# A change to a kernel

A Trainium2 kernel in Tile for eight cores. Each change is traced through the code before it is run; then its result is given, and at the end why.

## The inputs

From the reference program:

~~~python
kernel_name = 'mk_decoder_preln_d1_seqx_r4_0e44dd'
~~~

The reference program's inputs, by name, type and shape, before any split over the cores:

~~~text
x: bfloat16 [4, 512, 256]
ctx_768: bfloat16 [4, 512, 192]
L0_attn_Wq: bfloat16 [256, 256]
L0_attn_Wk: bfloat16 [256, 256]
L0_attn_Wv: bfloat16 [256, 256]
L0_attn_Wo: bfloat16 [256, 256]
L0_attn_bo: bfloat16 [256]
L0_xattn_Wq: bfloat16 [256, 256]
L0_xattn_bq: bfloat16 [256]
L0_xattn_Wkv: bfloat16 [192, 512]
L0_xattn_bkv: bfloat16 [512]
L0_xattn_Wo: bfloat16 [256, 256]
L0_xattn_bo: bfloat16 [256]
L0_ffn_gate_weight: bfloat16 [8, 256]
L0_ffn_ln_gamma: bfloat16 [256]
L0_ffn_ln_beta: bfloat16 [256]
L0_ffn_wi: bfloat16 [8, 256, 1024]
L0_ffn_wo: bfloat16 [8, 1024, 256]
L0_ffn_conf_w1: bfloat16 [128, 256]
L0_ffn_conf_b1: bfloat16 [128]
L0_ffn_conf_w2: bfloat16 [1, 128]
L0_ffn_conf_b2: bfloat16 [1]
L0_ffn_comp_w: bfloat16 [1, 256]
L0_ffn_comp_b: bfloat16 [1]
~~~

## The kernel

This version passes the check below. Parts that the changes do not touch are left out, as marked.

~~~python
import numpy as np
import ml_dtypes
import concourse.bass as bass
import concourse.tile as tile
from concourse import mybir
BF = mybir.dt.bfloat16
F32 = mybir.dt.float32
F16 = mybir.dt.float16
I32 = mybir.dt.int32
U32 = mybir.dt.uint32
ALU = mybir.AluOpType
ACTF = mybir.ActivationFunctionType
AX = mybir.AxisListType
NH = 16
EPS = 1e-5
NB = 11
# ... lines 17 to 22 left out
def host_tables():
# ... lines 24 to 32 left out
    tk = np.zeros((128, 2, 2, 256))
# ... lines 34 to 36 left out
    th, mb = [], []
    for h in range(2):
        tq = np.zeros((128, 2, 2, 128))
        mbh = np.zeros((128, 2, 512))
        for u in range(2):
            pq = 2 * (128 * u + i) + h
            ang = f[:, None] * pq[None, :]
            tq[:, u, 0], tq[:, u, 1] = np.cos(ang), np.sin(ang) * sgn[:, None]
# ... lines 45 to 51 stand in the diff
    mh = (d[:, None] // 16 == np.arange(8)[None, :]).astype(np.float32)
    e8 = np.tile(np.arange(8)[None, :], (128, 1))
    tc0 = np.concatenate(
        [np.eye(128), tri, np.ones((128, 128)), mh, 8.0 - e8, np.tile(np.arange(160)[None, :], (128, 1))], axis=1
    ).astype(bf)
    tk = tk.reshape(128, 2, 512).transpose(1, 0, 2).astype(bf)
    coef = np.zeros((8, 128, 16), np.float32)
# ... lines 59 to 63 left out
def kernel(tc, ins, outs):
# ... lines 65 to 76 left out
    ):
        cache = {}
        def t(name, shape, dt=BF):
            if name not in cache:
                cache[name] = sb.tile(shape, dt, name=name)
            return cache[name]
        def psc(shape=(128, 1024), dt=F32):
            return ps.tile(list(shape), dt, name="sc", tag="sc")
        def pm(shape, dt=F32):
            return ps.tile(shape, dt, name="m", tag="m")
        def po(shape, dt=F32):
            return ps.tile(shape, dt, name="o", tag="o")
        xs = t("xs", [128, 2, 2, 256])
        xv = ins["x"][0].rearrange("(u j two) d -> j u (two d)", u=2, two=2)
        nc.sync.dma_start(out=xs[:, 0].rearrange("p a d -> p (a d)"), in_=xv[:, 0])
        wqkv = t("wqkv", [128, 3, 2, 256])
# ... lines 93 to 117 stand in the diff
        nc.vector.memset(cx[:, :, 192:256], 0.0)
        nc.vector.memset(wkv[64:128, 1, :], 0.0)
        nc.sync.dma_start(out=cx[:, :, 0:192], in_=ins["ctx_768"][0].rearrange("(k p) d -> p k d", p=128))
# ... lines 121 to 123 left out
        for i, n in enumerate(["L0_attn_Wo", "L0_xattn_Wq", "L0_xattn_Wo"]):
            nc.sync.dma_start(out=w3[:, i], in_=ins[n][:, :].rearrange("(k p) d -> p k d", p=128))
        bob = t("bob", [128, 2, 256])
        xo = t("xo", [128, 2, 256])
# ... lines 128 to 150 left out
        epsb = t("epsb", [128, 2], F32)
# ... lines 152 to 158 left out
        Ph = [t(f"Ph{u}", [128, 2, 8, 128]) for u in range(2)]
        V = t("V", [128, 4, NH, 17])
        V2 = t("V2", [128, 4, NH, 17])
# ... lines 162 to 164 left out
        wsw = t("wsw", [128, 2, 2, 256])
        mhf = t("mhf", [128, 8], F32)
        def swap_weights(i, cp_):
            s4 = wqkv[:, i].rearrange("p k (a two) -> p k a two", two=2)
            d4 = wsw[:, i].rearrange("p k (a two) -> p k a two", two=2)
            cp_(d4[:, :, :, 0], s4[:, :, :, 1])
            cp_(d4[:, :, :, 1], s4[:, :, :, 0])
        def ln_stats(srcs, nm):
            n = len(srcs)
            st = t("st" + nm, [128, n, 6], F32)
            mv = t("mv" + nm, [128, n, 2], F32)
            for i, s in enumerate(srcs):
                nc.vector.bn_stats(out=st[:, i], in_=s)
                nc.vector.bn_aggr(out=mv[:, i], in_=st[:, i])
            rs = t("rs" + nm, [128, n], F32)
            nc.scalar.activation(rs[:], mv[:, :, 1], ACTF.Ln, bias=epsb[:, 0:1])
            nc.scalar.activation(rs[:], rs[:], ACTF.Exp, scale=-0.5)
            return mv, rs
        def mask8(eng, dst, src, hs=range(8)):
            h0, h1 = hs[0], hs[-1] + 1
# ... lines 185 to 193 left out
            for h in hs:
                if eng == "s":
                    nc.scalar.activation(dst[:, h], src, ACTF.Copy, scale=mhf[:, h : h + 1])
                else:
                    nc.gpsimd.tensor_scalar(
                        out=dst[:, h], in0=src, scalar1=mhf[:, h : h + 1], scalar2=1.0, op0=ALU.mult, op1=ALU.mult
                    )
        xnT = t("xnT", [128, 2, 4, 2, 64])
        QTm = t("QTm", [128, 2, 2, 8, 128])
# ... lines 203 to 339 stand in the diff
            for hd in range(NH):
                ct, h = hd // 8, hd % 8
                sp = pm([128, 512])
                if a == 0:
                    nc.tensor.matmul(sp[:], lhsT=QTm[:, u, ct, h, :], rhs=KT[:, ct, :], start=True, stop=True)
                else:
                    nc.tensor.matmul(sp[:], lhsT=Q2m[:, u, ct, h, :], rhs=K2T[:, ct, :], start=True, stop=True)
# ... lines 347 to 354 left out
                pp = xnT[:, 0].rearrange("p a b j -> p (a b j)")
                nc.scalar.activation(pp, ss[:], ACTF.Exp, scale=0.25, bias=mx[:])
                tp = pm([128, 4, 128], BF)
                for kt in range(4):
                    nc.tensor.transpose(tp[:, kt], pp[:, kt * 128 : (kt + 1) * 128], ident)
                pT = xnT[:, 1].rearrange("p a b j -> p a (b j)")
                nc.vector.tensor_copy(pT, tp[:])
# ... lines 362 to 380 stand in the diff
            nc.vector.tensor_tensor(out=res_out, in0=yp[:], in1=res_in, op=ALU.add)
        x2 = t("x2", [128, 2, 256], F32)
        x2b = t("x2b", [128, 2, 256], F32)
        x3 = t("x3", [128, 2, 256], F32)
# ... lines 385 to 402 stand in the diff
                    nc.tensor.matmul(
                        qp[:, ct], lhsT=w3[:, 1, k, ct * 128 : (ct + 1) * 128], rhs=xT[:, k], start=(k == 0), stop=(k == 1)
                    )
            q2 = wk.tile([128, 2, 128], BF, name="q2")
            for ct in range(2):
# ... lines 408 to 414 left out
        def ln34(u):
            st = t(f"st3{u}", [128, 6], F32)
            mv = t(f"mv3{u}", [128, 2], F32)
            nc.vector.bn_stats(out=st[:], in_=x3[:, u])
            nc.vector.bn_aggr(out=mv[:], in_=st[:])
            rs = t(f"rs3{u}", [128, 4], F32)
            nc.scalar.activation(rs[:, 0:1], mv[:, 1:2], ACTF.Ln, scale=1.0 + EPS, bias=epsb[:, 1:2])
# ... lines 422 to 432 stand in the diff
            )
            nc.gpsimd.tensor_tensor(out=resid[:, u], in0=x3[:, u], in1=xr[:], op=ALU.add)
        gwg = t("gwg", [128, 2, 8])
        gwb = t("gwb", [128, 2, 8])
# ... lines 437 to 452 stand in the diff
            nc.vector.tensor_reduce(out=m[:, 0:1], in_=lp[:], axis=AX.X, op=ALU.max)
            v = t(f"gv{u}", [128, 8], F32)
            nc.vector.scalar_tensor_tensor(out=v[:], in0=lp[:], scalar=m[:, 0:1], in1=w8, op0=ALU.is_equal, op1=ALU.mult)
            mv = t(f"gmv{u}", [128, 1], F32)
            nc.vector.tensor_reduce(out=mv[:], in_=v[:], axis=AX.X, op=ALU.max)
# ... lines 458 to 465 stand in the diff
            nc.vector.reciprocal(th[:, 1], th[:, 1])
            sm = t(f"sm{u}", [128, 1], F32)
            nc.vector.scalar_tensor_tensor(
                out=th[:, 0], in0=th[:, 0], scalar=1.0, in1=th[:, 1], op0=ALU.add, op1=ALU.mult, accum_out=sm[:]
            )
            nc.vector.reciprocal(wgt[:, u : u + 1], sm[:])
        def route(u):
            oh = ohc[:, 8 * u : 8 * u + 8]
            rk = pm([128, 2, 8])
            nc.tensor.matmul(rk[:, 0], lhsT=tri, rhs=oh, start=True, stop=True)
            nc.tensor.matmul(rk[:, 1], lhsT=ones, rhs=oh, start=True, stop=True)
            P = t(f"Pm{u}", [128, 384])
# ... lines 478 to 491 left out
        def gather(u, P, s0, s1, XT):
            gp = pm([128, 2, s1 - s0])
            for k in range(2):
                nc.tensor.matmul(gp[:, k], lhsT=z[:, u, k * 128 : (k + 1) * 128], rhs=P[:, s0:s1], start=True, stop=True)
            n = s1 - s0
            for a0 in range(0, n, 128):
                a1 = min(n, a0 + 128)
                for k in range(2):
                    nc.vector.tensor_scalar(
                        out=XT[:, k, s0 + a0 : s0 + a1],
                        in0=gp[:, k, a0:a1],
                        scalar1=colT[:, k : k + 1],
                        scalar2=colT[:, 2 + k : 3 + k],
                        op0=ALU.mult,
                        op1=ALU.add,
# ... lines 507 to 521 stand in the diff
                nc.vector.tensor_scalar(
# ... lines 523 to 535 stand in the diff
            nc.vector.tensor_scalar(out=P[:, 256:384], in0=iotaX, scalar1=r[:, 3:4], scalar2=None, op0=ALU.is_equal)
        def flat(ap, pat):
            return ap.rearrange(pat)
        alias = {
            (0, 0): flat(Q2m[:, 0], "p a h q -> p (a h q)"),
            (0, 1): flat(Q2m[:, 1], "p a h q -> p (a h q)"),
# ... lines 542 to 552 left out
        def spare_weights(u):
            xidi = t(f"xidi{u}", [128, 3], I32)
            for k in range(3):
                s = spare(u, 0, k)
                if u == 0:
                    ev = nc.values_load(xidi[0:1, k : k + 1], engines=(mybir.EngineType.SP,), min_val=0, max_val=7)
                    nc.sync.dma_start(out=wix[:, k], in_=wi[:, bass.ds(ev, 1)].rearrange("p o k i -> p (o k) i"))
                else:
                    ev = nc.values_load(xidi[0:1, k : k + 1], engines=(mybir.EngineType.DVE,), min_val=0, max_val=7)
                    for h in range(2):
                        nc.vector.tensor_copy(s[h], wi[:, bass.ds(ev, 1), h].rearrange("p o i -> p (o i)"))
            for k in range(3):
                s = spare(u, 1, k)
                ev = nc.values_load(xidi[0:1, k : k + 1], engines=(mybir.EngineType.Pool,), min_val=0, max_val=7)
                for h in range(2):
                    nc.gpsimd.tensor_copy(s[h], wo[:, bass.ds(ev, 1), 4 * h : 4 * h + 4].rearrange("p o i d -> p (o i d)"))
        def w_up(u, b, k, i):
            if b < 8:
                return wi[:, b, k, i * 128 : (i + 1) * 128]
            return spare(u, 0, b - 8)[k][:, i * 128 : (i + 1) * 128]
        def w_down(u, b, i):
# ... lines 574 to 633 stand in the diff
            nc.vector.tensor_scalar(out=lt[:], in0=rflat, scalar1=1e25, scalar2=None, op0=ALU.is_lt)
            sf = t("sf", [128, 64], F32)
            cnt = t("cnt", [128, 1], F32)
            nc.vector.scalar_tensor_tensor(
                out=sf[:], in0=rflat, scalar=1e-30, in1=lt[:], op0=ALU.is_gt, op1=ALU.mult, accum_out=cnt[:]
            )
            nc.vector.tensor_copy(ohc[:, 16:17], cnt[:])
# ... lines 641 to 645 left out
        def exchange_onehots():
            with tc.collective(replica_groups=ALLC, shared_outs=[ohall[:]], sems=1) as cc:
                (recv,) = cc.sems
                cc.remote_dma_broadcast_einops(ohall[:], ohc[:], remote_sem=recv, repeat="R p f -> S p R f")
                cc.wait_inc(recv, 16, acquire=[ohall[:]])
        def capacity():
# ... lines 652 to 660 left out
            for u in range(2):
# ... lines 662 to 665 left out
                for i, (l, r) in enumerate(seq):
                    nc.tensor.matmul(rg[:, u], lhsT=l, rhs=r, start=(i == 0), stop=(i == len(seq) - 1))
            for u in range(2):
                kk = wk.tile([128, 8], F32, name="kk")
                nc.vector.tensor_scalar(out=kk[:], in0=rg[:, u], scalar1=511.5, scalar2=None, op0=ALU.is_lt)
# ... lines 671 to 677 stand in the diff
                nc.tensor.matmul(cp[:], lhsT=PT[:, g], rhs=Y[:, g], start=(g == 0), stop=(g == 2))
            nc.vector.scalar_tensor_tensor(
                out=fin[:, u], in0=cp[:], scalar=keep[:, u : u + 1], in1=resid[:, u], op0=ALU.mult, op1=ALU.add
            )
        def output(u):
            with tc.collective(replica_groups=ALLC, shared_outs=[every[u]], sems=1) as cc:
                (recv,) = cc.sems
                cc.remote_dma_broadcast_einops(every[u], fin[:, u], remote_sem=recv, repeat="R p f -> S p R f")
                cc.wait_inc(recv, 16, acquire=[every[u]])
            ev_ = every[u].rearrange("p (b two) d -> p b two d", two=2)
            if u == 0:
                nc.sync.dma_start(out=ov[u], in_=ev_)
# ... lines 690 to 740 stand in the diff
                nc.gpsimd.tensor_copy(bvb[:, k], colT[:, 24 + k : 25 + k].to_broadcast([128, 128]))
            bp = pm([128, 256])
            for k in range(2):
                nc.tensor.matmul(bp[:], lhsT=bvb[:, k], rhs=w3[:, 2, k], start=(k == 0), stop=(k == 1))
            nc.vector.tensor_tensor(out=bo2[:], in0=bp[:], in1=bob[:, 1], op=ALU.add)
        def gate_setup():
            for k in range(2):
                nc.gpsimd.tensor_scalar(
                    out=gwg[:, k], in0=colT[:, 8 + 8 * k : 16 + 8 * k], scalar1=colT[:, k : k + 1], scalar2=1.0, op0=ALU.mult, op1=ALU.mult
# ... lines 750 to 776 stand in the diff
        tot = t("tot", [1, 1], F32)
        nc.vector.tensor_reduce(out=tot[:], in_=pc[0:1, :], axis=AX.X, op=ALU.add)
        flag = t("flag", [1, 1], I32)
        nc.vector.tensor_copy(flag[:], tot[:])
        rv = nc.values_load(flag[0:1, 0:1], min_val=0, max_val=65536)
        with tc.If(rv < 65536):
# ... lines 783 to 794 stand in the diff
~~~

## The check

Each version is built for the chip and then run in the instruction-level simulator with its race detector on. The run must end, and the outputs must be finite and agree with the reference within bounds. A version can fail by a data race, a semaphore race, a deadlock, NaN or inf, wrong values, a read of memory that it has not written, or a refusal by the build. The simulator fills memory that was never written with NaN and refuses most reads of bytes that still belong to an earlier tile. Tile gives a tile its slot at its first write; tiles of one tag take their slots in the order in which the code first writes them, while other ready work may be reordered; a deadlock over slots is found when the kernel is built. The race detector takes semaphore waits and drains, with what follows from them, as order. Queue order serves between TensorE's matmuls and transposes, except in the row-tile case below; on another engine it does not order a compute instruction's write after an earlier compute instruction's read, whatever the distance. It also counts as data races, when nothing orders them, two engines on one PSUM bank and 32-partition quadrant, reads included; two matmuls from different row tiles of one tiling mode into one bank and quadrant; and two Pool instructions in which different Q7 cores both read or both write the same 16 partitions, the cores being counted from each operand's start partition. A wait on an engine's compute instruction covers its earlier compute instructions. Most reads of SBUF or PSUM bytes last written under another tensor's name are refused, padding included.

## Change 1, to the kernel above

~~~diff
--- before.py
+++ after.py
@@ -45,7 +45,9 @@
             mbh[:, u] = np.where(posk[None, :] <= pq[:, None], 0.0, -1e30)
         md = (posk[0:128, None] <= (2 * j64 + h)[None, :]).astype(np.float32)
         trip = (2 * i[:, None] + 1 - h < 2 * i[None, :] + h).astype(np.float32)
-        th.append(np.concatenate([tq.reshape(128, 512), md, trip], axis=1))
+        sel = np.zeros((128, 2, 128))
+        sel[:, h] = np.eye(128)
+        th.append(np.concatenate([sel.reshape(128, 256), tq.reshape(128, 512), md, trip], axis=1))
         mb.append(mbh)
     th = np.stack(th).astype(bf)
     tri = (i[:, None] < i[None, :]).astype(np.float32)
@@ -93,25 +95,23 @@
         wq_v = [ins[n][:, :].rearrange("(k p) d -> p k d", p=128) for n in ["L0_attn_Wq", "L0_attn_Wk", "L0_attn_Wv"]]
         c0 = t("c0", [128, 560])
         nc.scalar.dma_start(out=c0[:], in_=tc0_d[:, :])
-        nc.sync.dma_start(out=wqkv[:, 0], in_=wq_v[0])
-        nc.scalar.dma_start(out=wqkv[:, 1], in_=wq_v[1])
+        nc.scalar.dma_start(out=wqkv[:, 0], in_=wq_v[0])
         nc.scalar.preload_act_table_set("natural_log_exp_and_others")
-        with tc.high_priority():
-            pidp = nc.tensor.partition_id()
-            hp_ = nc.tensor.snap(pidp % 2)
         pid = nc.sync.partition_id()
         hh = nc.sync.snap(pid % 2)
         ident, tri, ones = c0[:, 0:128], c0[:, 128:256], c0[:, 256:384]
         mh, w8 = c0[:, 384:392], c0[:, 392:400]
         iota32, iotaX = c0[:, 400:432], c0[:, 432:560]
-        ch = t("ch", [128, 704])
+        ch = t("ch", [128, 960])
         nc.sync.dma_start(out=ch[:], in_=th_d[bass.ds(hh, 1)].rearrange("o p w -> (o p) w"))
-        tabq = ch[:, 0:512].rearrange("p (u s q) -> p u s q", u=2, s=2)
-        mdiag, trip = ch[:, 512:576], ch[:, 576:704]
+        sel = ch[:, 0:256].rearrange("p (i j) -> p i j", i=2)
+        tabq = ch[:, 256:768].rearrange("p (u s q) -> p u s q", u=2, s=2)
+        mdiag, trip = ch[:, 768:832], ch[:, 832:960]
         tabk = t("tabk", [128, 2, 2, 256])
+        nc.sync.dma_start(out=wqkv[:, 1], in_=wq_v[1])
+        nc.sync.dma_start(out=xs[:, 1].rearrange("p a d -> p (a d)"), in_=xv[:, 1])
         nc.sync.dma_start(out=tabk[:, 0].rearrange("p s q -> p (s q)"), in_=tk_d[0])
         nc.sync.dma_start(out=wqkv[:, 2], in_=wq_v[2])
-        nc.sync.dma_start(out=xs[:, 1].rearrange("p a d -> p (a d)"), in_=xv[:, 1])
         nc.sync.dma_start(out=tabk[:, 1].rearrange("p s q -> p (s q)"), in_=tk_d[1])
         cx = t("cx", [128, 4, 256])
         wkv = t("wkv", [128, 2, 512])
@@ -203,137 +203,167 @@
         Q2m = t("Q2m", [128, 2, 2, 8, 128])
         KT = t("KT", [128, 2, 512])
         K2T = t("K2T", [128, 2, 512])
-        def stage1q(u):
-            if u == 0:
-                nc.gpsimd.tensor_copy(mhf[:], mh)
-                swap_weights(0, nc.gpsimd.tensor_copy)
-                swap_weights(1, nc.gpsimd.tensor_copy)
-            xn = wk.tile([128, 2, 256], BF, name="xn")
+        xq = t("xq", [128, 2, 2, 128])
+        xn = t("xn", [128, 2, 2, 256])
+        qr = t("qr", [128, 2, 2, 128])
+        def s1_stats(u):
+            st = t(f"st1{u}", [128, 2, 6], F32)
+            mv = t(f"mv1{u}", [128, 2, 2], F32)
             for i in range(2):
-                mv1, rs1 = ln_stats([xs[:, u, i]], f"1{u}{i}")
+                nc.vector.bn_stats(out=st[:, i], in_=xs[:, u, i])
+            for i in range(2):
+                nc.vector.bn_aggr(out=mv[:, i], in_=st[:, i])
+            rs = t(f"rs1{u}", [128, 2], F32)
+            nc.scalar.activation(rs[:], mv[:, :, 1], ACTF.Ln, bias=epsb[:, 0:1])
+            nc.scalar.activation(rs[:], rs[:], ACTF.Exp, scale=-0.5)
+            return mv, rs
+        def s1_norm(u, mv, rs):
+            for i in range(2):
                 nc.vector.tensor_scalar(
-                    out=xn[:, i], in0=xs[:, u, i], scalar1=mv1[:, 0, 0:1], scalar2=rs1[:, 0:1], op0=ALU.subtract, op1=ALU.mult
+                    out=xn[:, u, i], in0=xs[:, u, i], scalar1=mv[:, i, 0:1], scalar2=rs[:, i : i + 1], op0=ALU.subtract, op1=ALU.mult
                 )
+        def s1_transpose(u):
+            sp = po([128, 2, 128])
+            for k in range(2):
+                for i in range(2):
+                    nc.tensor.matmul(sp[:, k], lhsT=xn[:, u, i, k * 128 : (k + 1) * 128], rhs=sel[:, i], start=(i == 0), stop=(i == 1))
+            nc.scalar.copy(xq[:, u], sp[:])
+            for i in range(2):
                 pt = pm([128, 2, 128], BF)
                 for k in range(2):
-                    nc.tensor.transpose(pt[:, k], xn[:, i, k * 128 : (k + 1) * 128], ident)
-                ev = nc.vector.tensor_copy if (u, i) == (0, 1) else nc.scalar.copy
-                ev(xnT[:, :, 2 * u : 2 * u + 2, i, :], pt[:].rearrange("p k (a j) -> p k a j", a=2))
-            qp = pm([128, 2, 2, 128])
+                    nc.tensor.transpose(pt[:, k], xn[:, u, i, k * 128 : (k + 1) * 128], ident)
+                nc.scalar.copy(xnT[:, :, 2 * u : 2 * u + 2, i, :], pt[:].rearrange("p k (a j) -> p k a j", a=2))
+        def s1_qproj(u):
+            qp = po([128, 2, 2, 128])
             for ct in range(2):
                 for s in range(2):
                     w = wqkv[:, 0] if s == 0 else wsw[:, 0]
                     for k in range(2):
                         nc.tensor.matmul(
-                            qp[:, ct, s],
-                            lhsT=w[:, k, ct * 128 : (ct + 1) * 128],
-                            rhs=xnT[:, k, 2 * u : 2 * u + 2, bass.ds(hp_, 1), :],
-                            start=(k == 0),
-                            stop=(k == 1),
+                            qp[:, ct, s], lhsT=w[:, k, ct * 128 : (ct + 1) * 128], rhs=xq[:, u, k], start=(k == 0), stop=(k == 1)
                         )
+            return qp
+        def s1_qrope(u, qp):
             tq = wk.tile([128, 2, 2, 128], BF, name="tq")
             nc.vector.tensor_tensor(
                 out=tq[:], in0=qp[:], in1=tabq[:, u, None].to_broadcast([128, 2, 2, 128]), op=ALU.mult
             )
-            qr = wk.tile([128, 2, 128], BF, name="qr")
-            nc.vector.tensor_tensor(out=qr[:], in0=tq[:, :, 0], in1=tq[:, :, 1], op=ALU.add)
-            if u == 0:
-                mask8("s", QTm[:, u, 0], qr[:, 0], range(5, 8))
-                mask8("v", QTm[:, u, 0], qr[:, 0], range(0, 5))
-                mask8("g", QTm[:, u, 1], qr[:, 1], range(4, 8))
-                mask8("v", QTm[:, u, 1], qr[:, 1], range(0, 4))
-            else:
-                mask8("v", QTm[:, u, 0], qr[:, 0])
-                mask8("g", QTm[:, u, 1], qr[:, 1])
-        def stage1kv(u):
-            for ct in range(2):
-                kp = pm([128, 2, 256])
-                for s in range(2):
-                    w = wqkv[:, 1] if s == 0 else wsw[:, 1]
-                    for k in range(2):
-                        nc.tensor.matmul(
-                            kp[:, s],
-                            lhsT=w[:, k, ct * 128 : (ct + 1) * 128],
-                            rhs=xnT[:, k, 2 * u : 2 * u + 2],
-                            start=(k == 0),
-                            stop=(k == 1),
-                        )
-                tk = wk.tile([128, 2, 256], BF, name="tk")
-                nc.vector.tensor_tensor(out=tk[:], in0=kp[:], in1=tabk[:, u], op=ALU.mult)
-                nc.vector.tensor_tensor(out=KT[:, ct, 256 * u : 256 * u + 256], in0=tk[:, 0], in1=tk[:, 1], op=ALU.add)
+            nc.vector.tensor_tensor(out=qr[:, u], in0=tq[:, :, 0], in1=tq[:, :, 1], op=ALU.add)
+        def s1_kproj(u, ct, kp):
+            for s in range(2):
+                w = wqkv[:, 1] if s == 0 else wsw[:, 1]
+                for k in range(2):
+                    nc.tensor.matmul(
+                        kp[:, s],
+                        lhsT=w[:, k, ct * 128 : (ct + 1) * 128],
+                        rhs=xnT[:, k, 2 * u : 2 * u + 2],
+                        start=(k == 0),
+                        stop=(k == 1),
+                    )
+        def s1_krope(u, ct, kp):
+            tk = wk.tile([128, 2, 256], BF, name="tk")
+            nc.vector.tensor_tensor(out=tk[:], in0=kp, in1=tabk[:, u], op=ALU.mult)
+            nc.vector.tensor_tensor(out=KT[:, ct, 256 * u : 256 * u + 256], in0=tk[:, 0], in1=tk[:, 1], op=ALU.add)
+        def s1_v(u):
             vp = pm([128, 2, 256])
             for j in range(2):
-                kt = 2 * u + j
                 for k in range(2):
-                    nc.tensor.matmul(
-                        vp[:, j], lhsT=xnT[:, k, kt], rhs=wqkv[:, 2, k], start=(k == 0), stop=(k == 1)
-                    )
+                    nc.tensor.matmul(vp[:, j], lhsT=xnT[:, k, 2 * u + j], rhs=wqkv[:, 2, k], start=(k == 0), stop=(k == 1))
             nc.scalar.copy(V[:, 2 * u : 2 * u + 2, :, 0:16], vp[:].rearrange("p j (h d) -> p j h d", d=16))
+        def g_kv1():
+            ks = [pm([128, 2, 256])]
+            s1_kproj(1, 0, ks[0])
+            yield
+            s1_krope(1, 0, ks[0][:])
+            ks.append(pm([128, 2, 256]))
+            s1_kproj(1, 1, ks[1])
+            yield
+            s1_krope(1, 1, ks[1][:])
+            s1_v(1)
         Pb = t("Pb", [128, 4, 8, 128])
         pcount = [0]
         rcs = t("rcs", [128, 2, 2, NH], F32)
-        def attn_fast(a, u):
-            O = po([128, NH, 17])
-            Vt = V if a == 0 else V2
+        def make_chunks(a, u):
             if a == 0:
                 kts = [[0]] if u == 0 else [[0, 1], [2]]
-                chunks = [[(ct, kt, 0)] for g in kts for ct in range(2) for kt in g]
-                chunks.append([(0, 2 * u + 1, 64), (1, 2 * u + 1, 64)])
+                cs = [[(ct, kt, 0)] for g in kts for ct in range(2) for kt in g]
+                cs.append([(0, 2 * u + 1, 64), (1, 2 * u + 1, 64)])
             else:
-                chunks = [[(ct, kt, 0)] for ct in range(2) for kt in range(4)]
-            state = {"first": True, "n": 0}
-            total = sum(len(c) for c in chunks) * 8
-            def scores(ch_):
-                sc = psc()
-                n = 0
-                for ct, kt, q0 in ch_:
-                    w = 128 - q0
-                    ks = slice(kt * 128, (kt + 1) * 128)
-                    K, Q = (KT, QTm) if a == 0 else (K2T, Q2m)
-                    hw = 512 // w
-                    for h0 in range(0, 8, hw):
-                        hn = min(8, hw)
-                        nc.tensor.matmul(
-                            sc[:, n : n + hn * w], lhsT=K[:, ct, ks], rhs=Q[:, u, ct, h0 : h0 + hn, q0:128], start=True, stop=True
-                        )
-                        n += hn * w
-                return sc
-            def expo(ch_, sc):
-                if ch_[0][2] == 0:
-                    P = Pb[:, pcount[0] % 4]
-                    pcount[0] += 1
-                    nc.scalar.activation(P.rearrange("p h q -> p (h q)"), sc[:], ACTF.Exp, scale=0.25)
-                    if a == 0 and ch_[0][1] == 2 * u:
-                        v = P[:, :, 0:64]
-                        nc.vector.tensor_tensor(
-                            out=v, in0=v, in1=mdiag[:, None, :].to_broadcast([128, 8, 64]), op=ALU.mult
-                        )
-                    return [P]
-                P = Ph[u]
-                v = P[:].rearrange("p c h q -> p (c h) q")[:, :, 64:128]
-                nc.scalar.activation(v, sc[:].rearrange("p (c q) -> p c q", q=64), ACTF.Exp, scale=0.25)
-                nc.vector.tensor_tensor(out=v, in0=v, in1=mdiag[:, None, :].to_broadcast([128, 16, 64]), op=ALU.mult)
-                return [P[:, 0], P[:, 1]]
-            def pv(ch_, Ps):
-                for (ct, kt, q0), P in zip(ch_, Ps):
-                    for h in range(8):
-                        state["n"] += 1
-                        nc.tensor.matmul(
-                            O[:, ct * 8 + h, :],
-                            lhsT=P[:, h, :],
-                            rhs=Vt[:, kt, ct * 8 + h, :],
-                            start=state["first"],
-                            stop=state["n"] == total,
-                            skip_group_check=True,
-                        )
-                        state["first"] = False
+                cs = [[(ct, kt, 0)] for ct in range(2) for kt in range(4)]
+            ph = {"a": a, "u": u, "total": sum(len(c) for c in cs) * 8, "n": 0, "O": None}
+            return [(ph, c, i == len(cs) - 1) for i, c in enumerate(cs)]
+        def scores(chunk):
+            ph, c, _ = chunk
+            a, u = ph["a"], ph["u"]
+            sc = psc()
+            n = 0
+            for ct, kt, q0 in c:
+                w = 128 - q0
+                K, Q = (KT, QTm) if a == 0 else (K2T, Q2m)
+                hw = 512 // w
+                for h0 in range(0, 8, hw):
+                    hn = min(8, hw)
+                    nc.tensor.matmul(
+                        sc[:, n : n + hn * w],
+                        lhsT=K[:, ct, kt * 128 : (kt + 1) * 128],
+                        rhs=Q[:, u, ct, h0 : h0 + hn, q0:128],
+                        start=True,
+                        stop=True,
+                    )
+                    n += hn * w
+            return sc
+        def expo(chunk, sc):
+            ph, c, _ = chunk
+            u = ph["u"]
+            if c[0][2] == 0:
+                P = Pb[:, pcount[0] % 4]
+                pcount[0] += 1
+                nc.scalar.activation(P.rearrange("p h q -> p (h q)"), sc[:], ACTF.Exp, scale=0.25)
+                return [P], (P[:, :, 0:64] if ph["a"] == 0 and c[0][1] == 2 * u else None)
+            P = Ph[u]
+            v = P[:].rearrange("p c h q -> p (c h) q")[:, :, 64:128]
+            nc.scalar.activation(v, sc[:].rearrange("p (c q) -> p c q", q=64), ACTF.Exp, scale=0.25)
+            return [P[:, 0], P[:, 1]], v
+        def cut(v):
+            if v is not None:
+                n = v.shape[1]
+                nc.vector.tensor_tensor(out=v, in0=v, in1=mdiag[:, None, :].to_broadcast([128, n, 64]), op=ALU.mult)
+        def pv(chunk, Ps):
+            ph, c, _ = chunk
+            if ph["O"] is None:
+                ph["O"] = po([128, NH, 17])
+            Vt = V if ph["a"] == 0 else V2
+            for (ct, kt, q0), P in zip(c, Ps):
+                for h in range(8):
+                    ph["n"] += 1
+                    nc.tensor.matmul(
+                        ph["O"][:, ct * 8 + h, :],
+                        lhsT=P[:, h, :],
+                        rhs=Vt[:, kt, ct * 8 + h, :],
+                        start=ph["n"] == 1,
+                        stop=ph["n"] == ph["total"],
+                        skip_group_check=True,
+                    )
+        def attention(chunks, sides):
+            active, pending = [], []
             scs = [scores(chunks[0]), scores(chunks[1])]
             for i, c in enumerate(chunks):
-                Ps = expo(c, scs[i])
+                Ps, v = expo(c, scs[i])
+                active += [f() for f in sides.get(i, [])]
+                active = [g for g in active if next(g, StopIteration) is not StopIteration]
                 if i + 2 < len(chunks):
                     scs.append(scores(chunks[i + 2]))
-                pv(c, Ps)
-            return O
+                cut(v)
+                pending.append((c, Ps))
+                keep_last = v is not None and not c[2]
+                while len(pending) > (1 if keep_last else 0):
+                    pv(*pending.pop(0))
+            for g in active:
+                for _ in g:
+                    pass
+        def run(g):
+            for _ in g:
+                pass
         def attn_slow(a, u, mbt):
             O = po([128, NH, 17])
             Vt = V if a == 0 else V2
@@ -362,19 +392,24 @@
                 for kt in range(4):
                     nc.tensor.matmul(O[:, hd, :], lhsT=pT[:, kt], rhs=Vt[:, kt, hd, :], start=(kt == 0), stop=(kt == 3))
             return O
-        def normalise(a, u, O, wo_i, res_in, res_out):
+        def g_norm(a, u, getO, wo_i, res_in, res_out):
+            if a == 1:
+                nc.gpsimd.tensor_tensor(out=x2b[:, u], in0=x2[:, u], in1=bo2[:], op=ALU.add)
+            O = getO()
             rc = rcs[:, a, u]
             nc.vector.reciprocal(rc, O[:, :, 16])
             cxh = wk.tile([128, NH, 16], BF, name="cxh")
             nc.vector.tensor_tensor(
                 out=cxh[:], in0=O[:, :, 0:16], in1=rc[:, :, None].to_broadcast([128, NH, 16]), op=ALU.mult
             )
+            yield
             pt = pm([128, 2, 128], BF)
             cf2 = cxh[:].rearrange("p h d -> p (h d)")
             for k in range(2):
                 nc.tensor.transpose(pt[:, k], cf2[:, k * 128 : (k + 1) * 128], ident)
             cT = wk.tile([128, 2, 128], BF, name="cT")
             nc.vector.tensor_copy(cT[:], pt[:])
+            yield
             yp = pm([128, 256])
             for k in range(2):
                 nc.tensor.matmul(yp[:], lhsT=cT[:, k], rhs=w3[:, wo_i, k], start=(k == 0), stop=(k == 1))
@@ -385,18 +420,20 @@
         xb = t("xb", [128, 2, 256], F32)
         colT = t("colT", [128, 26], F32)
         bo2 = t("bo2", [128, 256], F32)
-        def q2_proj(u):
+        def g_q2(u):
             mv, rs = ln_stats([x2[:, u]], f"2{u}")
+            yield
             xn2 = wk.tile([128, 256], BF, name="xn2")
             nc.vector.tensor_scalar(
                 out=xn2[:], in0=x2[:, u], scalar1=mv[:, 0, 0:1], scalar2=rs[:, 0:1], op0=ALU.subtract, op1=ALU.mult
             )
-            nc.gpsimd.tensor_tensor(out=x2b[:, u], in0=x2[:, u], in1=bo2[:], op=ALU.add)
+            yield
             pt = pm([128, 2, 128], BF)
             for k in range(2):
                 nc.tensor.transpose(pt[:, k], xn2[:, k * 128 : (k + 1) * 128], ident)
             xT = wk.tile([128, 2, 128], BF, name="xT")
             nc.vector.tensor_copy(xT[:], pt[:])
+            yield
             qp = pm([128, 2, 128])
             for ct in range(2):
                 for k in range(2):
@@ -422,11 +459,13 @@
             nc.scalar.activation(rs[:, 1:2], rs[:, 0:1], ACTF.Exp, scale=-0.5)
             nc.scalar.activation(rs[:, 2:3], mv[:, 1:2], ACTF.Ln, bias=epsb[:, 0:1])
             last = nc.scalar.activation(rs[:, 3:4], rs[:, 2:3], ACTF.Exp, scale=-0.5)
+            yield
             nc.vector.tensor_scalar(
                 out=z[:, u], in0=x3[:, u], scalar1=mv[:, 0:1], scalar2=rs[:, 1:2], op0=ALU.subtract, op1=ALU.mult
             )
             return mv, rs, last
-        def residual(u, mv, rs):
+        def residual(u):
+            mv, rs = fr[u][0:2]
             xr = wk.tile([128, 256], F32, name="xr", bufs=1)
             nc.vector.tensor_scalar(
                 out=xr[:], in0=x3[:, u], scalar1=mv[:, 0:1], scalar2=rs[:, 3:4], op0=ALU.subtract, op1=ALU.mult
@@ -437,16 +476,18 @@
         bbc = t("bbc", [128, 2, 128])
         ohc = t("ohc", [128, 17])
         wgt = t("wgt", [128, 2], F32)
-        def gating(u):
+        def g_gating(u):
             oh = ohc[:, 8 * u : 8 * u + 8]
-            lp = pm([128, 8])
-            for k in range(2):
-                nc.tensor.matmul(lp[:], lhsT=bbc[:, k], rhs=gwb[:, k], start=(k == 0), stop=False)
+            yield
             pt = pm([128, 2, 128], BF)
             for k in range(2):
                 nc.tensor.transpose(pt[:, k], z[:, u, k * 128 : (k + 1) * 128], ident)
             zT = wk.tile([128, 2, 128], BF, name="zT")
             nc.vector.tensor_copy(zT[:], pt[:])
+            yield
+            lp = pm([128, 8])
+            for k in range(2):
+                nc.tensor.matmul(lp[:], lhsT=bbc[:, k], rhs=gwb[:, k], start=(k == 0), stop=False)
             for k in range(2):
                 nc.tensor.matmul(lp[:], lhsT=zT[:, k], rhs=gwg[:, k], start=False, stop=(k == 1))
             m = t(f"gm{u}", [128, 2], F32)
@@ -458,8 +499,10 @@
             nc.vector.tensor_scalar(out=oh, in0=v[:], scalar1=mv[:, 0:1], scalar2=None, op0=ALU.is_equal)
             lg = t(f"lg{u}", [128, 8], F32)
             nc.vector.tensor_scalar(out=lg[:], in0=lp[:], scalar1=m[:, 0:1], scalar2=None, op0=ALU.subtract)
-            return lg
-        def weight(u, lg):
+            lgs[u] = lg
+        lgs = {}
+        def weight(u):
+            lg = lgs[u]
             th = t(f"th{u}", [128, 2, 8], F32)
             nc.scalar.activation(th[:, 0], lg[:], ACTF.Tanh, scale=0.5)
             nc.gpsimd.tensor_scalar(out=th[:, 1], in0=th[:, 0], scalar1=-1.0, scalar2=1.0, op0=ALU.mult, op1=ALU.add)
@@ -507,15 +550,18 @@
                     )
         zer = t("zer", [128, 8], F32)
         nc.gpsimd.memset(zer[:], 0.0)
-        def extras(u, rk, r, P):
+        def g_extras(u, rk, r, P):
             oh = ohc[:, 8 * u : 8 * u + 8]
             xe = t(f"xe{u}", [128, 4, 8], F32)
             nE = xe[:, 3]
             nc.vector.tensor_copy(nE, rk[:, 1])
+            nc.vector.tensor_scalar(out=r[:, 2:3], in0=r[:, 0:1], scalar1=31.5, scalar2=-1000.0, op0=ALU.is_lt, op1=ALU.mult)
             nc.vector.tensor_scalar(out=xe[:, 0], in0=nE, scalar1=32.5, scalar2=None, op0=ALU.is_gt)
+            yield
             nc.vector.scalar_tensor_tensor(out=xe[:, 0], in0=nE, scalar=64.5, in1=xe[:, 0], op0=ALU.is_gt, op1=ALU.add)
             nc.vector.scalar_tensor_tensor(out=xe[:, 0], in0=nE, scalar=96.5, in1=xe[:, 0], op0=ALU.is_gt, op1=ALU.add)
             nc.vector.tensor_tensor_scan(out=xe[:, 1], data0=xe[:, 0], data1=zer[:], initial=0.0, op0=ALU.add, op1=ALU.add)
+            yield
             xid = t(f"xid{u}", [128, 4], F32)
             tmp8 = t(f"tmp8{u}", [128, 3, 8], F32)
             for k in range(3):
@@ -523,13 +569,13 @@
                     out=tmp8[:, k], in0=xe[:, 1], scalar1=float(k) + 0.5, scalar2=None, op0=ALU.is_lt, op1=ALU.add, accum_out=xid[:, k : k + 1]
                 )
             xidi = t(f"xidi{u}", [128, 3], I32)
+            nc.vector.tensor_tensor(out=xe[:, 2], in0=xe[:, 1], in1=xe[:, 0], op=ALU.subtract)
             nc.vector.tensor_scalar(out=xidi[:], in0=xid[:, 0:3], scalar1=7.0, scalar2=None, op0=ALU.min)
-            nc.vector.tensor_tensor(out=xe[:, 2], in0=xe[:, 1], in1=xe[:, 0], op=ALU.subtract)
+            yield
             sc8 = t(f"sc8{u}", [128, 8], F32)
             nc.vector.scalar_tensor_tensor(
                 out=sc8[:], in0=xe[:, 2], scalar=32.0, in1=oh, op0=ALU.mult, op1=ALU.mult, accum_out=r[:, 1:2]
             )
-            nc.vector.tensor_scalar(out=r[:, 2:3], in0=r[:, 0:1], scalar1=31.5, scalar2=-1000.0, op0=ALU.is_lt, op1=ALU.mult)
             nc.vector.tensor_scalar(
                 out=r[:, 3:4], in0=r[:, 0:1], scalar1=r[:, 1:2], scalar2=r[:, 2:3], op0=ALU.add, op1=ALU.add
             )
@@ -574,60 +620,65 @@
             if b < 8:
                 return wo[:, b, i]
             return spare(u, 1, b - 8)[i // 4][:, (i % 4) * 256 : (i % 4 + 1) * 256]
-        def combine_matrix(u, P):
+        def combine_matrix(u):
+            P = fr[u][5]
             pt = pm([128, 3, 128], BF)
             for g in range(3):
                 nc.tensor.transpose(pt[:, g], P[:, g * 128 : (g + 1) * 128], ident)
             PT = t(f"PT{u}", [128, 3, 128])
             nc.vector.tensor_copy(PT[:], pt[:])
-            return PT
-        def experts_up(u, XT, hT, g):
-            blocks = list(range(4 * g, min(NB, 4 * g + 4)))
-            nb = len(blocks)
+        hTs = [t(f"hT{u}", [128, NB, 8, 32]) for u in range(2)]
+        XTs = [t(f"XT{u}", [128, 2, 352]) for u in range(2)]
+        def blocks_of(g):
+            return list(range(4 * g, min(NB, 4 * g + 4)))
+        def g_up(u, g, hold):
             hp = psc([128, 4, 8, 32])
-            for j, b in enumerate(blocks):
+            hold[(u, g)] = hp
+            for j, b in enumerate(blocks_of(g)):
                 for i in range(8):
                     for k in range(2):
                         nc.tensor.matmul(
                             hp[:, j, i],
                             lhsT=w_up(u, b, k, i),
-                            rhs=XT[:, k, b * 32 : (b + 1) * 32],
+                            rhs=XTs[u][:, k, b * 32 : (b + 1) * 32],
                             start=(k == 0),
                             stop=(k == 1),
                         )
+                    yield
+        def gelu(u, g, hold):
+            nb = len(blocks_of(g))
             nc.scalar.activation(
-                hT[:, 4 * g : 4 * g + nb].rearrange("p b i s -> p (b i s)"),
-                hp[:, 0:nb].rearrange("p b i s -> p (b i s)"),
+                hTs[u][:, 4 * g : 4 * g + nb].rearrange("p b i s -> p (b i s)"),
+                hold[(u, g)][:, 0:nb].rearrange("p b i s -> p (b i s)"),
                 ACTF.Gelu,
             )
-        def experts_down(u, hT, Y, g):
-            blocks = list(range(4 * g, min(NB, 4 * g + 4)))
-            nb = len(blocks)
+        def down(u, g):
+            nb = len(blocks_of(g))
             yp = pm([128, 256])
             for i in range(8):
-                for j, b in enumerate(blocks):
+                for j, b in enumerate(blocks_of(g)):
                     nc.tensor.matmul(
                         yp[32 * j : 32 * j + 32, :],
-                        lhsT=hT[:, b, i],
+                        lhsT=hTs[u][:, b, i],
                         rhs=w_down(u, b, i),
                         start=(i == 0),
                         stop=(i == 7),
                         tile_position=(0, 32 * j),
                     )
-            nc.vector.tensor_copy(Y[0 : 32 * nb, g], yp[0 : 32 * nb])
+            nc.vector.tensor_copy(Ys[u][0 : 32 * nb, g], yp[0 : 32 * nb])
         Ys = [t(f"Y{u}", [128, 3, 256]) for u in range(2)]
         for u in range(2):
             nc.gpsimd.memset(Ys[u][96:128, 2], 0.0)
-        def front(u):
-            mv, rs, last = ln34(u)
-            lg = gating(u)
+        fr = {}
+        def g_front(u):
+            mv, rs, last = yield from ln34(u)
+            fr[u] = [mv, rs, last]
+            yield from g_gating(u)
+            yield
             rk, r, P = route(u)
-            XT = t(f"XT{u}", [128, 2, 352])
-            gather(u, P, 0, 256, XT)
-            extras(u, rk, r, P)
-            gather(u, P, 256, 352, XT)
-            residual(u, mv, rs)
-            return last, lg, P, XT
+            fr[u] += [rk, r, P]
+            yield
+            gather(u, P, 0, 256, XTs[u])
         def ohcount():
             rflat = rcs[:].rearrange("p a u h -> p (a u h)")
             lt = t("lt", [128, 64], F32)
@@ -671,7 +722,8 @@
                 nc.vector.scalar_tensor_tensor(
                     out=kk[:], in0=kk[:], scalar=1.0, in1=ohc[:, 8 * u : 8 * u + 8], op0=ALU.mult, op1=ALU.mult, accum_out=keep[:, u : u + 1]
                 )
-        def finish(u, PT, Y):
+        def finish(u):
+            PT, Y = cache[f"PT{u}"], Ys[u]
             nc.vector.tensor_tensor(out=keep[:, u : u + 1], in0=keep[:, u : u + 1], in1=wgt[:, u : u + 1], op=ALU.mult)
             cp = po([128, 256])
             for g in range(3):
@@ -690,51 +742,88 @@
             else:
                 nc.sync.dma_start(out=ov[u, :, 0:2], in_=ev_[:, 0:2])
                 nc.scalar.dma_start(out=ov[u, :, 2:4], in_=ev_[:, 2:4])
-        def moe_rest(fr):
-            ohcount()
-            exchange_onehots()
-            last = fr[1][0]
+        def moe_tail(between):
+            hold = {}
+            def fillers():
+                yield from g_up(0, 0, hold)
+                yield from g_up(0, 1, hold)
+            fill = fillers()
+            def pe_fill(n):
+                for _ in range(n):
+                    next(fill, None)
+            ext = g_extras(0, *fr[0][3:6])
+            for n in between:
+                next(ext, None)
+                pe_fill(n)
+            run(ext)
+            run(fill)
+            last = fr[1][2]
             with tc.issue_after(last.ins):
-                pre = nc.scalar.preload_act_table_set("gelu_and_others")
+                nc.scalar.preload_act_table_set("gelu_and_others")
                 with tc.issue_after(last.ins):
-                    PTs, hTs = [], []
-                    for u in range(2):
-                        _, lg, P, XT = fr[u]
-                        hT = t(f"hT{u}", [128, NB, 8, 32])
-                        experts_up(u, XT, hT, 0)
-                        experts_up(u, XT, hT, 1)
-                        experts_down(u, hT, Ys[u], 0)
-                        experts_down(u, hT, Ys[u], 1)
-                        spare_weights(u)
-                        experts_up(u, XT, hT, 2)
-                        weight(u, lg)
-                        PTs.append(combine_matrix(u, P))
-                        if u == 0:
-                            capacity()
-                        experts_down(u, hT, Ys[u], 2)
-                        finish(u, PTs[u], Ys[u])
-                        output(u)
-        def cross_kv():
+                    ohcount()
+                    exchange_onehots()
+                    gelu(0, 0, hold)
+                    gelu(0, 1, hold)
+                    spare_weights(0)
+                    gather(0, fr[0][5], 256, 352, XTs[0])
+                    down(0, 0)
+                    ext = g_extras(1, *fr[1][3:6])
+                    run(g_up(1, 0, hold))
+                    gelu(1, 0, hold)
+                    down(0, 1)
+                    run(ext)
+                    weight(0)
+                    spare_weights(1)
+                    residual(0)
+                    run(g_up(0, 2, hold))
+                    gelu(0, 2, hold)
+                    combine_matrix(0)
+                    gather(1, fr[1][5], 256, 352, XTs[1])
+                    run(g_up(1, 1, hold))
+                    gelu(1, 1, hold)
+                    capacity()
+                    down(0, 2)
+                    finish(0)
+                    output(0)
+                    residual(1)
+                    weight(1)
+                    down(1, 0)
+                    run(g_up(1, 2, hold))
+                    gelu(1, 2, hold)
+                    combine_matrix(1)
+                    down(1, 1)
+                    down(1, 2)
+                    finish(1)
+                    output(1)
+        def g_ckv():
             ptc = pm([128, 26], BF)
             nc.tensor.transpose(ptc[:], rows[:], ident[0:26, 0:26])
             nc.vector.tensor_copy(colT[:], ptc[:])
-            cxT = t("cxT", [128, 2, 4, 128])
+            gate_setup()
+            yield
+            cxT = xs[:].rearrange("p a b (c d) -> p a (b c) d", d=128)
             for kt in range(4):
+                if kt == 2:
+                    yield
                 pt = pm([128, 2, 128], BF)
                 for k in range(2):
                     nc.tensor.transpose(pt[:, k], cx[:, kt, k * 128 : (k + 1) * 128], ident)
                 nc.scalar.copy(cxT[:, :, kt], pt[:])
             for ct in range(2):
+                yield
                 kp = pm([128, 512])
                 for k in range(2):
                     nc.tensor.matmul(kp[:], lhsT=wkv[:, k, ct * 128 : (ct + 1) * 128], rhs=cxT[:, k], start=(k == 0), stop=(k == 1))
                 nc.scalar.activation(K2T[:, ct], kp[:], ACTF.Identity, bias=colT[:, 6 + ct : 7 + ct])
             for kt2 in range(2):
+                yield
                 vp = pm([128, 2, 256])
                 for j in range(2):
                     for k in range(2):
                         nc.tensor.matmul(vp[:, j], lhsT=cxT[:, k, 2 * kt2 + j], rhs=wkv[:, k, 256:512], start=(k == 0), stop=(k == 1))
                 nc.scalar.copy(V2[:, 2 * kt2 : 2 * kt2 + 2, :, 0:16], vp[:].rearrange("p j (h d) -> p j h d", d=16))
+            yield
             nc.gpsimd.memset(V2[:, :, :, 16:17], 1.0)
             bvb = t("bvb", [128, 2, 128])
             for k in range(2):
@@ -750,27 +839,57 @@
                 )
                 nc.gpsimd.tensor_copy(gwb[:, k], colT[:, 8 + 8 * k : 16 + 8 * k])
                 nc.gpsimd.tensor_copy(bbc[:, k], colT[:, 2 + k : 3 + k].to_broadcast([128, 128]))
-        stage1q(0)
-        stage1kv(0)
-        stage1q(1)
-        O0 = attn_fast(0, 0)
-        stage1kv(1)
-        for u in range(2):
-            nc.gpsimd.tensor_tensor(out=xb[:, u], in0=xo[:, u], in1=bob[:, 0], op=ALU.add)
-        cross_kv()
-        normalise(0, 0, O0, 0, xb[:, 0], x2[:, 0])
-        q2_proj(0)
-        O1 = attn_fast(0, 1)
-        normalise(0, 1, O1, 0, xb[:, 1], x2[:, 1])
-        q2_proj(1)
-        C0 = attn_fast(1, 0)
-        gate_setup()
-        normalise(1, 0, C0, 2, x2b[:, 0], x3[:, 0])
-        fr = [front(0)]
-        C1 = attn_fast(1, 1)
-        normalise(1, 1, C1, 2, x2b[:, 1], x3[:, 1])
-        fr.append(front(1))
-        moe_rest(fr)
+        E = mybir.EngineType
+        with tc.manual_schedule(engines={E.PE, E.Activation, E.DVE}):
+            nc.gpsimd.tensor_copy(mhf[:], mh)
+            swap_weights(0, nc.gpsimd.tensor_copy)
+            swap_weights(1, nc.gpsimd.tensor_copy)
+            st = s1_stats(0)
+            s1_norm(0, *st)
+            s1_transpose(0)
+            st = s1_stats(1)
+            qp = s1_qproj(0)
+            s1_qrope(0, qp)
+            kp = psc([128, 2, 2, 256])
+            for ct in range(2):
+                s1_kproj(0, ct, kp[:, ct])
+            s1_norm(1, *st)
+            s1_krope(0, 0, kp[:, 0])
+            mask8("g", QTm[:, 0, 1], qr[:, 0, 1])
+            mask8("s", QTm[:, 0, 0], qr[:, 0, 0], range(4, 8))
+            mask8("v", QTm[:, 0, 0], qr[:, 0, 0], range(0, 4))
+            s1_v(0)
+            s1_krope(0, 1, kp[:, 1])
+            s1_transpose(1)
+            qp = s1_qproj(1)
+            s1_qrope(1, qp)
+            mask8("g", QTm[:, 1, 1], qr[:, 1, 1])
+            mask8("v", QTm[:, 1, 0], qr[:, 1, 0])
+            for u in range(2):
+                nc.gpsimd.tensor_tensor(out=xb[:, u], in0=xo[:, u], in1=bob[:, 0], op=ALU.add)
+            phases = [make_chunks(a, u) for a in range(2) for u in range(2)]
+            OP = [p[0][0] for p in phases]
+            def g_chain(u):
+                yield from g_norm(0, u, lambda: OP[u]["O"], 0, xb[:, u], x2[:, u])
+                yield from g_q2(u)
+            def g_chain3(u):
+                yield from g_norm(1, u, lambda: OP[2 + u]["O"], 2, x2b[:, u], x3[:, u])
+                yield from g_front(u)
+            attention(
+                sum(phases, []),
+                {
+                    0: [g_kv1],
+                    1: [g_ckv],
+                    3: [lambda: g_chain(0)],
+                    10: [lambda: g_chain(1)],
+                    18: [lambda: g_chain3(0)],
+                },
+            )
+            def between():
+                gaps = iter([12, 8, 20, 6, 6, 20, 8, 8])
+                for _ in g_chain3(1):
+                    yield next(gaps, 8)
+            moe_tail(between())
         tc.no_sync_barrier()
         pc = pm([128, 8])
         nc.tensor.matmul(pc[:], lhsT=ones, rhs=ohall[:, :, 16], start=True, stop=True)
@@ -783,12 +902,10 @@
             mbt = cx[:].rearrange("p a b -> p (a b)").rearrange("p (a b) -> p a b", a=2)
             nc.sync.dma_start(out=mbt, in_=mb_d[bass.ds(hh, 1)].rearrange("o p u w -> (o p) u w"))
             for u in range(2):
-                Os = attn_slow(0, u, mbt)
-                normalise(0, u, Os, 0, xb[:, u], x2[:, u])
-                q2_proj(u)
-            fr2 = []
+                run(g_norm(0, u, lambda: attn_slow(0, u, mbt), 0, xb[:, u], x2[:, u]))
+                run(g_q2(u))
             for u in range(2):
-                Os = attn_slow(1, u, None)
-                normalise(1, u, Os, 2, x2b[:, u], x3[:, u])
-                fr2.append(front(u))
-            moe_rest(fr2)
+                run(g_norm(1, u, lambda: attn_slow(1, u, None), 2, x2b[:, u], x3[:, u]))
+                if u == 0:
+                    run(g_front(0))
+            moe_tail(g for g in [0 for _ in g_front(1)])
~~~

### Trace

1. Hunks in order.
 - Host: `th` gains `sel` (256 columns) ahead of tq (512), md (64) and trip (128).
 - Loads: the PE partition id goes, `ch` is 960 wide, DMAs are reordered.
 - Stage 1: new tiles `xq`, `xn`, `qr`; `po` and `psc` are used for projections.
 - Attention: one pipeline over all four phases, side work as generators.
 - `g_norm`, `g_q2`, `ln34`, `g_gating` and `g_extras` gain yields; `rk` (tag m) now lives until `g_extras`.
 - MoE: `hTs`, `XTs`, `hold`; `g_up`, `gelu` and `down` are split, and `moe_tail` orders them.
 - `cxT` becomes a view of `xs`.
 - Main: `manual_schedule` over PE, ACT and DVE; the fallback is rewritten.

2. Table widths: 256+512+64+128 = 960. The slices 0:256, 256:768, 768:832 and 832:960 match the concatenation. The declaration of `th_d` is among the lines left out. `hp_` had one printed use, the old Q projection, and it is gone.

3. Does the selection matmul give the same Q input? `sel[:, h] = np.eye(128)` with the other half zero, so `sp[:, k]` is the sum over i of xn[:,u,i,k-slice].T @ sel[:,i], which is the transpose of row parity h. The old rhs was `xnT[:, k, 2u:2u+2, h, :]`, the same 128 columns in (a, j) order. `xn[:, u]` is written for both i by `s1_norm`, so zero times NaN does not arise. The fp32 sum of one bf16 value and zero rounds back exactly.

4. Stage 1 PSUM. `qp` is 2·2·128 fp32 = 2 KiB, one bank. `kp = psc([128,2,2,256])` is 4 KiB, one bank per ct, the size of an ordinary sc tile. Tag o: sp(0) is copied to xq before qp(0); qp(0) is read by `s1_qrope` before sp(1); sp(1) is copied before qp(1). One live o tile at a time is enough. `start` on `sp[:,1]` clears the bank's bits, as the Trainium skill's PSUM page says, but not data; group `sp[:,0]` has already ended.

5. Chunk counts: phase (0,0) has 2+1 = 3 (indices 0-2), (0,1) has 4+2+1 = 7 (3-9), (1,0) has 8 (10-17), (1,1) has 8 (18-25). Is every `O` complete when its chain reads it? Chunks 0 and 1 have a cut and are not last, so one pv is held over: i=0 none, i=1 pv(0), i=2 is last and flushes pv(1) and pv(2). Chain 0 starts at i=3 and reads O before pv(3) opens the next O. Chunks 7 and 8 also defer, and 9 flushes. Chains at 10 and 18 behave alike. Even a single o slot suffices. `Pb` rotates four ways with at most two P pending.

6. sc slots: scores 0 and 1 are live, `expo(0)` reads the first, then scores(2) is written. At most two are live. `kp` is last read by `s1_krope(0,1)` before scores(0).

7. Do scores run ahead of their operands? Chunk i+2 is scored after the sides of step i.
 - `g_kv1`: kproj(1,0) at i=0, krope and kproj(1,1) at 1, krope and V at 2. The first chunk with kt=2 is 7, scored at i=5.
 - `g_ckv` starts at 1: colT at 1, cxT kt 0-1 at 2, kt 2-3 at 3, K2T at 4 and 5, V2 at 6 and 7, ones column and bo2 at 8.
 - `g_chain(0)`: norm at 3, 4, 5 (with the statistics), xn2 at 6, xT at 7, Q2m at 8. Scores of chunk 10 come after the sides of i=8, so both Q2m and K2T precede. pv(10) comes at i=10, after the ones column.
 - `g_chain(1)`: 10 to 15; chunk 18 is scored at 16.
 - `g_chain3(0)` at 18 uses bo2 (done at 8) and Q-side gate data (done at 1).

8. `cxT = xs[...]`: xs is [128,2,2,256], and (b c) has strides 256 and 128, so the view is [128,2,4,128] under the same tensor name. The last reads of x from xs are in `s1_stats(1)` and `s1_norm(1)`, before attention. The residual uses `xo`. All four kt are written before K2T reads them. The write after read is Tile's to order. The view holds.

9. Tag m with PE, ACT and DVE in written order is the likeliest cycle. Which m tiles cross a yield? `ks[0]` over i=0 to 1, `ks[1]` over 1 to 2; each is read first in its next segment. At i=1 ks[1] is live with `ptc`: two. The `pt`, `yp`, `lp` and `qp` tiles are read inside their own segment. `rk` stays live: rk0 is written at i=24, `gp` at 25, two live. In `moe_tail` the first item of `between` runs only `g_norm` up to its first yield (no m tile), then `next(ext)` copies `rk[:, 1]` and frees rk0. rk1 is written late in `between` and held through gather, down(0,0) and down(0,1), each using one more m tile in turn; `run(ext)` then reads it. The peak is two. The m buffer count is in the lines left out; the old `gating` held `lp` while it wrote `pt`, so two slots existed.

10. The fallback: `[0 for _ in g_front(1)]` is evaluated at the call, so rk0, rk1 and gp can overlap in written order, three tiles. With two slots, does that close a cycle? The block is outside `manual_schedule`, and the copy `nE <- rk[:, 1]` for u=0 needs only rk0's matmuls and earlier reads of its own SBUF tiles, none of which needs gp. It is ready work that may be reordered ahead, so the slot is freed. No cycle follows; this is the least comfortable spot.

11. `g_up`: the yield sits in the i loop, after both k matmuls, so no accumulation pair is split. Two groups of 32 yields make 64; the gaps 12+8+20+6+6+20+8 = 80 exceed that, and `next(fill, None)` tolerates it. The two hp tiles fill the sc slots until gelu(0,0) and gelu(0,1), both emitted before `run(g_up(1,0))`. XTs[0][0:256] comes from the gather at i=25, before the first fill.

12. Tail order.
 - u=0: ext(0) precedes spare_weights(0) and gather 256:352; these precede g_up(0,2). combine, weight(0), residual(0), capacity and down(0,2) precede finish(0).
 - u=1: ext(1) precedes spare_weights(1) and its gather; weight(1), residual(1), combine(1) and all three downs precede finish(1).
 - `fr[u]` = mv, rs, last, rk, r, P, so [3:6] and [5] index correctly. `ln34` returns through `yield from`.
 - Both one-hots and all `rcs` are written before `ohcount` and `exchange_onehots`.
 - Most spare aliases are in lines left out; the printed ones are Q2m, last read by attention before the tail.

13. ACT order: `last` is u=1's final Exp, emitted before the gelu preload. Later ACT work is Gelu and Tanh, as in the passing order. The edges from `issue_after` point backwards in written order, so they agree with the manual order.

14. Semaphores and space. The collectives keep their bodies and one `recv` each. SBUF: ch +512 B, xq 1 KiB, xn 2 KiB, qr 1 KiB, against cxT's 2 KiB and the work tiles removed.

15. Weighing: no written order puts a read ahead of its write, and slot counts close at two for sc and m and one for o. The riskiest new access is `rk` held across the tail; in the main path it closes with `next(ext, None)` before the PE fill, in the fallback with free reordering. The forecast is a pass, with remaining doubt on slot pressure.

Verdict before the run: it passes the check (chance of passing: 73 in 100).

### Result

The version passed the check.

## Why change 1 passed

A near version read memory that it had not written, or went out of bounds:

~~~text
concourse.bass_interp.WorkerFailure: Worker process crashed during simulation: 1 (exit code 1), 2 (exit code 1), 3 (exit code 1), 4 (exit code 1), 5 (exit code 1), 6 (exit code 1), 7 (exit code 1), 8 (exit code 1)
Worker 1 raised RuntimeError: Attempt to read data for sbuf tensor bo2_211 (id: 45) accessed memory that's uninitialized
(The other workers' errors are in this exception's `raised`, and on stderr.)
~~~

From that version to this one:

~~~diff
--- before.py
+++ after.py
@@ -394,4 +394,6 @@
             return O
         def g_norm(a, u, getO, wo_i, res_in, res_out):
+            if a == 1:
+                nc.gpsimd.tensor_tensor(out=x2b[:, u], in0=x2[:, u], in1=bo2[:], op=ALU.add)
             O = getO()
             rc = rcs[:, a, u]
@@ -426,5 +428,4 @@
                 out=xn2[:], in0=x2[:, u], scalar1=mv[:, 0, 0:1], scalar2=rs[:, 0:1], op0=ALU.subtract, op1=ALU.mult
             )
-            nc.gpsimd.tensor_tensor(out=x2b[:, u], in0=x2[:, u], in1=bo2[:], op=ALU.add)
             yield
             pt = pm([128, 2, 128], BF)
~~~

The easiest place to break was the read of `bo2` in the residual-bias add. `bo2` is written only in the last segment of `g_ckv`, by `nc.vector.tensor_tensor(out=bo2[:], in0=bp[:], in1=bob[:, 1], op=ALU.add)`. That generator starts at chunk 1 and yields seven times, so the write is traced at chunk 8.

In the near version the add `out=x2b[:, u], in0=x2[:, u], in1=bo2[:]` stood in `g_q2` beside `xn2`. `g_chain(0)` starts at chunk 3 and reaches that segment at chunk 6, two before the write. Tile records a dependency on accesses already traced, so this read had no earlier write to wait for. The message names `bo2_211` as uninitialized. It names no instruction, but the repair moves only this add, and u=1 would reach it at chunk 13, after the write, so the reader is the u=0 add.

Here the add is under `if a == 1:` at the start of `g_norm`. `g_chain3(0)` traces it at chunk 18 and `g_chain3(1)` after all chunks, both past chunk 8. `x2` is complete by then, and `x2b` is read only later in the same `g_norm`. In the earlier kernel the whole of `cross_kv()` preceded `q2_proj(0)`. The deciding rule comes from the code and the message.

On a chip. No chip run of this version is shown, and a pass in the simulator leaves that open.

The trace in hindsight. The forecast was right. Step 7 decided it: it placed "ones column and bo2 at 8" and the first use in `g_chain3(0)` at 18, and those counts hold on recount, as do the others at chunks 3 to 16. The `next(ext, None)` of step 15 frees only the `rk` of u=0; that of u=1 is held until `run(ext)`, as step 9 has it. Step 7 did not dwell on the moved add, and step 15 ranked `rk` as the riskiest access instead, though the near version broke on `bo2`. Steps 9 and 10 rested on the unprinted buffer count of tag m, inferred from the old `gating`; step 12 left most spare aliases to unseen lines. The result settles that the build found no slot deadlock, in the fallback too. Whether the fallback arm gives right values was not run as far as the result shows.

To carry over. When straight-line setup becomes a generator interleaved with its consumers, count the yields on both sides and check that each buffer's write is traced before its first read; Tile cannot order a read after a write that the code issues later.
